# A change to a kernel

A Trainium2 kernel in raw Bass. Each change is traced through the code before it is run; then its result is given, and at the end why.

## The inputs

The reference program's inputs, by name, type and shape:

~~~text
x: float32 [64, 128, 128]
ctx_768: float32 [64, 77, 96]
L0_xattn_w_q: float32 [128, 1024]
L0_xattn_w_kv: float32 [96, 2048]
L0_xattn_w_out: float32 [1024, 128]
L0_xattn_b_out: float32 [128]
L0_ffn_router_w: float32 [8, 128]
L0_ffn_w1: float32 [8, 176, 128]
L0_ffn_w2: float32 [8, 128, 176]
L0_ffn_w3: float32 [8, 176, 128]
L0_ffn_sw1: float32 [176, 128]
L0_ffn_sw2: float32 [128, 176]
L0_ffn_sw3: float32 [176, 128]
~~~

## The kernel

This version passes the check below. Parts that the changes do not touch are left out, as marked.

~~~python
import numpy as np
import concourse.bass as bass
from concourse import mybir
from contextlib import ExitStack
NB, NQ, D = 64, 128, 128
NK, DC = 77, 96
H, DH = 16, 64
E, I = 8, 176
GB = 4
HK = H * NK
KR = 96
IC = I - 128
# ... lines 13 to 56 left out
S_AMAX, S_W13 = 9, 12
def program(nc, x_d, ctx_d, wq_d, wk_d, wv_d, wo_d, bo_d, rw_d, w1_d, w3_d, w2_d,
# ... lines 59 to 64 left out
    with stack:
# ... lines 66 to 179 left out
        names = ("ld_x0 ld_x1 ld_x2 ld_x3 ld_ctx0 ld_ctx1 ld_ctx2 ld_qk0 ld_qk1 ld_wv ld_wo ld_w1 ld_w3 ld_id "
                 "ld_w2e ld_w2 ld_kc ld_hc zs zx0 zx1 zx2 st_out "
                 "amax_zero amax_done amax_all m_turn m_low m_wide m_pow scale_step wv_lo_done "
                 "wo_hi_done wo_lo_done a_mm a_hi_done a_lo_done wv_hi_done half_set ones_set pt_zero "
                 "amax_f_done amax_f_all f_step w13_scaled w13_hi_done w13_lo_done w2_done hC_zero "
                 "s_S s_V s_G s_O s_PT s_out s_xT turn_hi turn_lo "
                 "a_G a_Vhi a_exp a_PThi a_Ohi a_xT a_cg a_cv a_x2h p_cv "
                 "d_max d_sub d_Vlo d_rec d_On d_PTlo d_res d_bn d_aggr d_cg d_tab d_step d_gate d_posy "
# ... lines 188 to 193 left out
        FIRST, LAST = -GB, NB + 1
# ... lines 195 to 204 left out
        def on(t, lo, hi):
            return lo <= t < hi
        def wait(eng, name, value):
            if value > 0:
                eng.wait_ge(s[name], value)
# ... lines 210 to 254 left out
        Y_TWO = LAST_TURN - LAST
# ... lines 256 to 279 left out
        def _(sp):
# ... lines 281 to 370 left out
            for t in range(1, LAST + 1):
# ... lines 372 to 386 left out
                if on(t, NB - GB + 2, LAST):
                    load_rows(t - NB + GB - 1)
            for n in range(NI + LAG + 2):
# ... lines 390 to 393 left out
                if n > 0:
                    clear_edges(LAST + n)
                if on(LAST + n - 8, LAST - 3, NB):
                    store_rows(LAST + n - 8)
# ... lines 398 to 401 left out
        def _(pool):
# ... lines 403 to 423 left out
            def place(c, t):
                now = xTm[:, (t + 1) % 2, :]
                at = kc[:, K_CAP:K_CAP + E] if c in P_START else base[:, c, :]
                pool.wait_ge(s["a_xT"], turn_count(t))
                step(pool.tensor_tensor(posx[:, :, :], now[:, T_RK:T_ALL].rearrange("p (b e) -> p b e", e=E),
                                        at.unsqueeze(1).broadcast_to([128, CB, E]), ALU.add))
                pool.tensor_tensor(base[:, c + 1, :], now[:, T_ALL:T_END], at, ALU.add).then_inc(s["p_base"], 1)
# ... lines 431 to 445 left out
            def scatters(t):
                b = t - S_SCATTER
                if on(b, 0, NB):
                    pool.wait_ge(s["p_pos"], b // CB + 1)
                    pool.wait_ge(s["p_x2lo"], b + 1)
                    if t > LAST:
# ... lines 452 to 455 left out
            def x2_rows(t):
                b = t - 4
                pool.wait_ge(s["p_rstd"], t + 2)
                pool.wait_ge(s["d_res"], b + 1)
# ... lines 460 to 492 left out
            def slot(t):
# ... lines 494 to 507 left out
                if on(t, 1, NB + 1):
# ... lines 509 to 511 left out
                    wait(pool, "d_res", t - 2)
# ... lines 513 to 539 left out
            for t in range(FIRST, LAST + 1):
# ... lines 541 to 544 left out
                if t == LAST:
# ... lines 546 to 561 left out
            for t in range(LAST + 1, TAIL + 1):
# ... lines 563 to 581 left out
        def _(act):
# ... lines 583 to 585 left out
                    act.wait_ge(s["ld_ctx2"], 16)
                wait(act, "s_G", 4 * (t + 4))
                act.activation(cg_hi[:, :], ctx_raw[:, ds((t + 4) * NK, GB * NK)], ACT.Copy).then_inc(s["a_cg"], 1)
            for q in range(4):
                act.wait_ge(s["a_mm"], q + 1)
                act.activation(a_hi[0:DC, q * 512:(q + 1) * 512], [*SB, QB[0]][q][0:DC, :], ACT.Copy,
                               scale=DH ** -0.5 / SX).then_inc(s["a_hi_done"], 1)
                if q == 1:
                    context_high(FIRST)
            act.wait_ge(s["ld_wv"], 16)
            act.activation(wv_hi[:, :], wv_raw, ACT.Copy).then_inc(s["wv_hi_done"], 1)
            def turn_out(t):
                lo, hi = turn_cols(t)
                act.wait_ge(s["s_xT"], turn_count(t))
                if lo == 0:
                    wait(act, "s_S", 3 * t)
                if hi >= T_RK:
                    wait(act, "p_lg", min(t - 6, NB))
                if hi == T_END:
                    wait(act, "p_base", PLACE_AT[t])
                act.activation(xTm[:, (t + 1) % 2, lo:hi], x_bank(t)[:, lo:hi], ACT.Copy).then_inc(s["a_xT"], 1)
            def x2_high(t):
                b = t - 4
                act.wait_ge(s["p_x2f"], b + 1)
                if b >= RING:
                    scattered(act, b - RING)
                    stored(act, b - RING)
                act.activation(x2cat[:, b % RING, 0:D], x2f[:, b % 2, :], ACT.Copy).then_inc(s["a_x2h"], 1)
            def slot(t):
                j = t % GB
                if on(t, -1, NB - 1):
                    wait(act, "s_V", 2 * t)
                    act.activation(cv_hi[:, (j + 1) % 2, :], ctx_raw[:, ds((t + 1) * NK, NK)], ACT.Copy).then_inc(s["a_cv"], 1)
                def v_high(k):
                    wait(act, "s_V", 2 * t + k + 1)
                    if k == 0:
                        wait(act, "s_O", 3 * (t - 1))
                    if t == 0:
                        act.wait_ge(s["scale_step"], 3)
                    act.activation(v_hi[0:NK, j % 2, 8 * k:8 * k + 8, 0:DH],
                                   WB[k][0:NK, :].rearrange("p (h n) -> p h n", h=8), ACT.Copy,
                                   scale=sc[0:NK, 6:7]).then_inc(s["a_Vhi"], 1)
                def exps(p):
                    lo, hi = SP[p]
                    wait(act, "d_sub", 3 * t + p + 1)
                    act.activation(P[:, j % 2, lo * NK:hi * NK], P[:, j % 2, lo * NK:hi * NK], ACT.Exp).then_inc(s["a_exp"], 1)
                def g_out(k):
                    wait(act, "s_G", 4 * (t + 4) + k + 1)
                    if k == 0 and j == 0:
                        wait(act, "s_S", 3 * t)
                    half_ = (t // GB + 1) % 2
                    act.activation(G[:, half_ * GB:half_ * GB + GB, 4 * j + k, :],
                                   g_bank(t, k).rearrange("p (b n) -> p b n", b=GB),
                                   ACT.Copy).then_inc(s["a_G"], 1)
                def pt_high(c):
                    wait(act, "s_PT", 4 * t + c + 1)
                    if c == 0:
                        wait(act, "s_O", 3 * (t - 1))
                        if t in (0, 1):
                            act.wait_ge(s["pt_zero"], 2)
                    act.activation(pt_hi[0:NK, j % 2, c * 512:(c + 1) * 512], QB[q_bank(j, c)][0:NK, :],
                                   ACT.Copy).then_inc(s["a_PThi"], 1)
                def O_high(k):
                    wait(act, "d_On", 3 * (t - 1) + k + 2)
                    wait(act, "turn_hi", 16 * (t - 1))
                    wait(act, "p_Olo", 2 * (t - 2) + k + 1)
                    half_ = slice(k * 512, (k + 1) * 512)
                    act.activation(O_hi[:, half_], O[:, (t + 1) % 2, half_], ACT.Copy).then_inc(s["a_Ohi"], 1)
                now, gon, old = on(t, 0, NB), on(t, FIRST, NB - GB), on(t, 1, NB + 1)
                if now:
                    v_high(0); v_high(1); exps(0); exps(1)
                if gon:
                    g_out(0)
# ... lines 659 to 685 stand in the diff
                                   scale=so[:, 3:4]).then_inc(s["wo_hi_done"], 1)
                if t in (S_W13, S_W13 + 2):
                    act.wait_ge(s["f_step"], 4)
                    raw, k = (w1_raw, 0) if t == S_W13 else (w3_raw, 1)
                    act.activation(raw, raw, ACT.Copy, scale=fs[:, 8 + k:9 + k]).then_inc(s["w13_scaled"], 1)
                if on(t, S_W13 + 1, S_W13 + 5):
                    w = 1 if t < S_W13 + 3 else 3
                    raw = w1_raw if w == 1 else w3_raw
                    act.wait_ge(s["w13_scaled"], 1 if w == 1 else 2)
                    if t in (S_W13 + 1, S_W13 + 3):
                        act.activation(w13A[w, "hi"][:, :], raw[:, 0:WE], ACT.Copy).then_inc(s["w13_hi_done"], 1)
                    else:
                        at = slice(0, CG) if w == 1 else slice(CG, 2 * CG)
                        act.activation(w13C["hi"][:, :, at], raw[:, WE:].rearrange("p (e n) -> p e n", n=CG),
                                       ACT.Copy).then_inc(s["w13_hi_done"], 1)
                if t == NB - 1:
                    act.wait_ge(s["ld_w2"], 48)
                    wait(act, "s_G", 4 * NB)
                    act.activation(w2[:, :], w2_raw[:, :], ACT.Copy, scale=fs[:, 10:11]).then_inc(s["w2_done"], 1)
            for t in range(FIRST, LAST):
                slot(t)
            def gate_C(n):
                wait(act, "f_C", n + 1)
                wait(act, "e_hC", n - 1)
                act.activation(siluC[0:IC, n % 2, :], WB[1][0:IC, :], ACT.Silu, scale=fs[0:IC, 11:12]).then_inc(s["g_sC"], 1)
            def gate_A(n):
                wait(act, "f_A", n + 1)
                wait(act, "e_hA", n - 1)
                act.activation(siluA[:, n % 2, :], SB[n % 2][:, :], ACT.Silu, scale=fs[:, 11:12]).then_inc(s["g_sA"], 1)
            def result_out(m):
                wait(act, "f_y", m + 1)
                if m >= 3:
                    act.wait_ge(s[f"st_y{m % 3}"], 16 * (m // 3))
                act.activation(ysb[:, m % 3, :], y_bank(m)[:, :], ACT.Copy).then_inc(s["g_y"], 1)
            for n in range(NI + LAG + 2):
                if on(n - LAG - 1, 0, NR):
                    result_out(n - LAG - 1)
                if n < NI:
                    gate_C(n)
                    gate_A(n)
                if LAST + n <= TAIL:
                    slot(LAST + n)
        @block.vector
        def _(dve):
            def first_context_low():
                dve.wait_ge(s["a_cg"], 1)
                dve.tensor_tensor(cg_lo[:, :], ctx_raw[:, 0:GB * NK], cg_hi[:, :].bitcast(F), ALU.subtract).then_inc(s["d_cg"], 1)
            def largest_of(k):
                dve.wait_ge(s["ld_wv" if k == 3 else f"ld_ctx{k}"], 16)
                if k == 3:
                    out, data = am3[0:DC, 1:2], wv_raw
                else:
                    out, data = amax[0:DC, k:k + 1], ctx_raw[:, CP[k][0] * NK:CP[k][1] * NK]
                dve.tensor_reduce(out, data, AX.X, ALU.max, apply_absolute_value=True).then_inc(s["amax_done"], 1)
            for q in range(4):
                dve.wait_ge(s["a_hi_done"], q + 1)
                dve.scalar_tensor_tensor(a_lo[0:DC, q * 512:(q + 1) * 512], [*SB, QB[0]][q][0:DC, :], DH ** -0.5 / SX,
                                         a_hi[0:DC, q * 512:(q + 1) * 512].bitcast(F), ALU.mult,
                                         ALU.subtract).then_inc(s["a_lo_done"], 1)
                if q == 0:
                    dve.wait_ge(s["amax_zero"], 1)
                    largest_of(0)
                if q == 1:
                    first_context_low()
                if q == 2:
                    largest_of(3)
            def largest_set():
                largest_of(1)
                dve.wait_ge(s["ld_wo"], 16)
                dve.tensor_reduce(am3[:, 2:3], wo_raw, AX.X, ALU.max, apply_absolute_value=True).then_inc(s["amax_done"], 1)
                largest_of(2)
                dve.wait_ge(s["amax_done"], 5)
                dve.tensor_reduce(am3[0:DC, 0:1], amax[0:DC, 0:3], AX.X, ALU.max).then_inc(s["amax_all"], 1)
            def powers(n):
# ... lines 760 to 764 left out
                dve.tensor_scalar(wide3[0:3, :].bitcast(U), low3[0:3, 1:2].bitcast(U).broadcast_to([3, 128]), 0x7F800000, None,
                                  ALU.bitwise_and).then_inc(s["m_wide"], 1)
# ... lines 767 to 787 left out
            def ffn_scales():
                dve.wait_ge(s["m_pow"], 2)
                dve.tensor_copy(fs[:, 0:3], WB[2][:, T_POW:T_POW + 3]).then_inc(s["f_step"], 1)
                dve.wait_ge(s["f_step"], 1)
                dve.reciprocal(fs[:, 4:7], fs[:, 0:3]).then_inc(s["f_step"], 1)
                dve.tensor_scalar(fs[:, 11:12], fs[:, 0:1], 1.0 / (WBOOST * SX), None, ALU.mult).then_inc(s["f_step"], 1)
                dve.wait_ge(s["f_step"], 3)
                dve.tensor_scalar(fs[:, 8:11], fs[:, 4:7], WBOOST, None, ALU.mult).then_inc(s["f_step"], 1)
                dve.tensor_scalar(fs[:, 12:13], fs[:, 4:5], 0.5 / (WBOOST * SX), None, ALU.mult).then_inc(s["f_step"], 1)
                dve.tensor_scalar(fs[:, 13:14], fs[:, 0:1], fs[:, 1:2], 2.0 / WBOOST, ALU.mult, ALU.mult).then_inc(s["f_step"], 1)
                dve.wait_ge(s["f_step"], 6)
                dve.tensor_scalar(fs[:, 14:15], fs[:, 13:14], fs[:, 2:3], None, ALU.mult).then_inc(s["f_step"], 1)
                dve.tensor_scalar(fs[:, 15:16], fs[:, 13:14], fs[:, 2:3], 1.0 / SX, ALU.mult, ALU.mult).then_inc(s["f_step"], 1)
                dve.wait_ge(s["f_step"], 8)
            def residual(t):
                wait(dve, "s_out", t - 1)
                wait(dve, "p_xb", t - 1)
                if t < NB:
                    wait(dve, "a_xT", turn_count(t))
                dve.scalar_tensor_tensor(X[:, t - 2, :], WB[2][:, 0:D], so[:, 4:5], xb[:, t % 2, :], ALU.mult,
                                         ALU.add).then_inc(s["d_res"], 1)
            def moments(t):
# ... lines 810 to 815 left out
                if two:
                    wait(dve, "d_res", t - 2)
# ... lines 818 to 884 left out
                if piece == 2:
                    step(dve.tensor_reduce(cum, below, AX.X, ALU.add))
                    step(dve.tensor_tensor(past, cums, iota.unsqueeze(2).broadcast_to([1, g, E]), ALU.is_le))
                if piece == 3:
                    step(dve.tensor_reduce(e_i, past, AX.X, ALU.add))
                    step(dve.tensor_tensor(past, past, cums, ALU.mult))
                if piece == 4:
                    step(dve.tensor_reduce(low_i, past, AX.X, ALU.max))
                    step(dve.tensor_tensor(row, iota, low_i, ALU.subtract))
                if piece == 5:
                    step(dve.tensor_scalar(row, row, float(GRAN), None, ALU.mult))
                    step(dve.tensor_scalar(tab[0:1, p, 0:g], e_i, 128.0, None, ALU.mult))
                if piece == 6:
                    step(dve.scalar_tensor_tensor(tab[0:1, p, m:m + g], e_i, float(CAP), row, ALU.mult, ALU.add))
                    step(dve.tensor_copy(tab[0:1, p, 2 * m:2 * m + E], base[0:1, c + 1, :]))
                if piece == 7:
                    step(dve.tensor_tensor(cnt, cum, n, ALU.subtract))
                    step(dve.scalar_tensor_tensor(cnt, cnt, float(GRAN), k[:, K_CAP:K_CAP + E], ALU.mult, ALU.subtract))
                if piece == 8:
                    step(dve.tensor_copy(step_e[:, 0:1], cnt[:, 0:1]))
                    dve.tensor_tensor(step_e[:, 1:E], cnt[:, 1:E], cnt[:, 0:E - 1], ALU.subtract).then_inc(s["d_tab"], 1)
                if piece == 9:
                    dve.wait_ge(s["d_tab"], p + 1)
                    step(dve.tensor_tensor(shift, flat.unsqueeze(2).broadcast_to([128, wide, E]),
                                           k[:, K_CAP:K_CAP + E].unsqueeze(1).broadcast_to([128, wide, E]), ALU.is_ge))
                if piece == 10:
                    step(dve.tensor_tensor(shift, shift, step_e.unsqueeze(1).broadcast_to([128, wide, E]), ALU.mult))
                if piece == 11:
                    step(dve.tensor_reduce(f[:, 0:wide], shift, AX.X, ALU.add))
                    dve.tensor_tensor(pos_y[:, lo:hi, :].rearrange("p c i -> p (c i)"), flat, f[:, 0:wide], ALU.add).then_inc(s["d_posy"], 1)
            def slot(t):
                j = t % GB
                def piece_max(p):
                    lo, hi = SP[p]
                    wait(dve, "s_S", 3 * t + p + 1)
                    dve.tensor_reduce(top[:, j % 2, lo:hi], SB[p][:, 0:(hi - lo) * NK].rearrange("p (h k) -> p h k", k=NK),
                                      AX.X, ALU.max).then_inc(s["d_max"], 1)
                def piece_sub(p):
                    lo, hi = SP[p]
                    wait(dve, "d_max", 3 * t + p + 1)
                    if p == 0:
                        wait(dve, "s_PT", 4 * (t - 1))
                        if t in (0, 1):
                            dve.wait_ge(s["wv_lo_done"], 1)
                    dve.tensor_tensor(P[:, j % 2, lo * NK:hi * NK].rearrange("p (h k) -> p h k", k=NK),
                                      SB[p][:, 0:(hi - lo) * NK].rearrange("p (h k) -> p h k", k=NK),
                                      top[:, j % 2, lo:hi].unsqueeze(2).broadcast_to([128, hi - lo, NK]),
                                      ALU.subtract).then_inc(s["d_sub"], 1)
                def v_low(k):
                    wait(dve, "a_Vhi", 2 * t + k + 1)
                    dve.scalar_tensor_tensor(v_lo[0:NK, j % 2, 8 * k:8 * k + 8, 0:DH],
                                             WB[k][0:NK, :].rearrange("p (h n) -> p h n", h=8), sc[0:NK, 6:7],
                                             v_hi[0:NK, j % 2, 8 * k:8 * k + 8, 0:DH], ALU.mult, ALU.subtract).then_inc(s["d_Vlo"], 1)
                def piece(p):
                    lo, hi = OP[p]
                    return SB[p][:, 0:(hi - lo) * (DH + 1)].rearrange("p (h n) -> p h n", n=DH + 1)
                def sums(p):
                    lo, hi = OP[p]
                    wait(dve, "s_O", 3 * (t - 1) + p + 1)
                    dve.reciprocal(rec[:, (j + 1) % 2, lo:hi].unsqueeze(2), piece(p)[:, :, DH:DH + 1]).then_inc(s["d_rec"], 1)
                def normed(p):
                    lo, hi = OP[p]
                    wait(dve, "d_rec", 3 * (t - 1) + p + 1)
                    wait(dve, "p_Olo", 2 * (t - 2))
                    dve.tensor_tensor(O[:, (j + 1) % 2, lo * DH:hi * DH].rearrange("p (h n) -> p h n", n=DH),
                                      piece(p)[:, :, 0:DH],
                                      rec[:, (j + 1) % 2, lo:hi].unsqueeze(2).broadcast_to([128, hi - lo, DH]),
                                      ALU.mult).then_inc(s["d_On"], 1)
                def pt_low(c):
                    wait(dve, "a_PThi", 4 * t + c + 1)
                    dve.tensor_tensor(pt_lo[0:NK, j % 2, c * 512:(c + 1) * 512], QB[q_bank(j, c)][0:NK, :],
                                      pt_hi[0:NK, j % 2, c * 512:(c + 1) * 512], ALU.subtract).then_inc(s["d_PTlo"], 1)
# ... lines 957 to 976 stand in the diff
                    moments(t)
                if t == -1:
                    largest_set()
                    powers(1)
                if t == 0:
                    ffn_largest(0)
                if t == 1:
                    dve.wait_ge(s["wo_hi_done"], 1)
                    dve.scalar_tensor_tensor(wo_lo[:, :, :], wo_raw.rearrange("p (c n) -> p c n", c=8), so[:, 3:4],
# ... lines 986 to 997 stand in the diff
            def turned(n):
                wait(dve, "f_T", n + 1)
                wait(dve, "f_B", n - 1)
                dve.tensor_copy(xT[:, n % 2, :, :].rearrange("p k n -> p (k n)"), QB[0][:, :].bitcast(HF)).then_inc(s["e_T"], 1)
            def hidden_C(n):
                wait(dve, "f_C", n + 1)
                wait(dve, "g_sC", n + 1)
                wait(dve, "f_y", n - HR + 1)
                if n < HR:
                    dve.wait_ge(s["hC_zero"], n + 1)
                dve.scalar_tensor_tensor(hC[0:IC, n % HR, :], WB[1][CG:CG + IC, :], fs[CG:CG + IC, 12:13], siluC[0:IC, n % 2, :],
                                         ALU.mult, ALU.mult).then_inc(s["e_hC"], 1)
            def hidden_A(n):
                wait(dve, "f_B", n + 1)
                wait(dve, "g_sA", n + 1)
                wait(dve, "f_y", n - HR + 1)
                dve.scalar_tensor_tensor(hA[:, n % HR, :], (SB[2], WB[0])[n % 2][:, :], fs[:, 12:13], siluA[:, n % 2, :],
                                         ALU.mult, ALU.mult).then_inc(s["e_hA"], 1)
            def X4(q):
                return X[:, q * GB:(q + 1) * GB, :].rearrange("p b n -> p (b n)")
            def shared_add(i):
                q = ORDER[i]
                wait(dve, "f_y", NR + i + 1)
                wait(dve, "e_add", max([u + 1 for u in (2 * q, 2 * q + 1) if add_at[u] < shared_at(q)], default=0))
                dve.scalar_tensor_tensor(X4(q), y_bank(NR + i)[:, :], fs[:, 14:15], X4(q), ALU.mult, ALU.add).then_inc(s["e_X"], 1)
            def add_gathered(u):
                q = u // 2
                if add_at[u] >= shared_at(q):
                    wait(dve, "e_X", ORDER.index(q) + 1)
                wait(dve, "e_add", u)
                if u < GATED:
                    wait(dve, "p_gate", GB * (u + 1))
                    last = dve.tensor_tensor(X4(q), X4(q), Yr[:, u % YR, :], ALU.add)
                else:
                    gathered(dve, u)
                    dve.wait_ge(s["d_gate"], q * GB // CB + 1)
                    for i in range(GB):
                        b, col = q * GB + i, u % 2 * CB + (q * GB + i) % CB
                        last = dve.scalar_tensor_tensor(X[:, b, :], Yr[:, u % YR, i * D:(i + 1) * D], best[:, b // CB, col:col + 1],
                                                        X[:, b, :], ALU.mult, ALU.add)
                last.then_inc(s["e_add"], 1)
            residual(LAST - 1)
            turned(0)
            for n in range(max(NI + LAG + 2, n_end)):
                if n + 1 < NR:
                    turned(n + 1)
                if n == 1:
                    moments(LAST + 1)
                if on(n - LAG - 1, NR, NI):
                    shared_add(n - LAG - 1 - NR)
                for u in range(2 * NS):
                    if add_at[u] == n:
                        add_gathered(u)
                if n < NI:
                    hidden_C(n)
                    hidden_A(n)
                if LAST + n <= TAIL:
                    slot(LAST + n)
                if n == 0:
                    residual(LAST)
        @block.tensor
        def _(pe):
            for q in range(4):
                pe.wait_ge(s["ld_qk0" if q == 0 else "ld_qk1"], 32)
                for i in range(4):
                    h = 4 * q + i
                    last = pe.matmul([*SB, QB[0]][q][0:DC, i * D:(i + 1) * D], wk_raw[:, h * DC:(h + 1) * DC],
                                     wq_raw[:, h * D:(h + 1) * D], start=True, stop=True)
                last.then_inc(s["a_mm"], 1)
            def three(out, w_hi, w_lo, m_hi, m_lo):
                pe.matmul(out, w_hi, m_hi, start=True, stop=False)
                pe.matmul(out, w_hi, m_lo, start=False, stop=False)
                return pe.matmul(out, w_lo, m_hi, start=False, stop=True)
            def project(t):
                if on(t, FIRST, NB - GB):
                    wait(pe, "a_G", 4 * (t + 4) + 1)
                wait(pe, "d_res", t - 2)
                if t == 2:
                    pe.wait_ge(s["wo_lo_done"], 1)
                wait(pe, "turn_hi", 16 * (t - 1))
                wait(pe, "turn_lo", 16 * (t - 1))
                for c in range(8):
                    pe.matmul(WB[2][:, 0:D], OT_hi[:, c, :], wo_hi[:, c, :], start=(c == 0), stop=False)
                    pe.matmul(WB[2][:, 0:D], OT_hi[:, c, :], wo_lo[:, c, :], start=False, stop=False)
                    last = pe.matmul(WB[2][:, 0:D], OT_lo[:, c, :], wo_hi[:, c, :], start=False, stop=(c == 7))
                last.then_inc(s["s_out"], 1)
            def turn(t):
                x, x2, lg, pre = turns(t)
                to = x_bank(t)
                if t < 2:
                    wait(pe, "a_G", 4 * (t + 4) + 1)
                if t == NB:
                    wait(pe, "d_PTlo", 4 * NB)
                if t > 62:
                    wait(pe, "a_xT", turn_count(t - 1))
                if x:
                    wait(pe, "p_xln", t + 2)
                    if t == -1:
                        pe.wait_ge(s["ld_id"], 48)
                    last = pe.transpose(to[:, 0:NQ], xln[:, (t + 1) % 2, :], ident[:, :])
                if x2:
                    wait(pe, "p_x2f", t - 3)
                    last = pe.transpose(to[:, T_X2:T_LG], x2f[:, t % 2, :], ident[:, :])
                if lg:
                    wait(pe, "a_xT", turn_count(t - 1))
                    last = pe.matmul(to[:, T_LG:T_RK], xTm[:, t % 2, T_X2:T_LG], rw[:, :], start=True, stop=True)
                if pre:
                    c = PLACE_AT[t]
                    if c == 0:
                        pe.wait_ge(s["ld_hc"], 16)
                    wait(pe, "p_M", c + 1)
                    flat = mh[:, :, :].rearrange("p b e -> p (b e)")
                    pe.matmul(to[:, T_RK:T_ALL], tri_h, flat, start=True, stop=False)
                    for i in range(1, CB):
                        pe.matmul(to[:, T_RK + i * E:T_ALL], one_h, flat[:, 0:(CB - i) * E], start=False, stop=(i == CB - 1))
                    for i in range(CB):
                        last = pe.matmul(to[:, T_ALL:T_END], one_h, mh[:, i, :], start=(i == 0), stop=(i == CB - 1))
                last.then_inc(s["s_xT"], 1)
# ... lines 1116 to 1125 stand in the diff
                def scores():
                    wait(pe, "a_xT", t + 1)
                    half_ = (t // GB) % 2
                    for p, (lo, hi) in enumerate(SP):
                        wait(pe, "a_G", 4 * (t - j) + (16 if t == 0 else hi))
                        wait(pe, "d_On", 3 * (t - 2) + p + 1)
                        pe.matmul(SB[p][:, 0:(hi - lo) * NK], xTm[:, j % 2, 0:NQ],
                                  G_flat[:, ds((half_ * GB + j) * HK + lo * NK, (hi - lo) * NK)],
                                  start=True, stop=True).then_inc(s["s_S"], 1)
                def values(k):
                    wait(pe, "p_cv", t + 1)
                    if k == 0:
                        wait(pe, "a_G", 4 * (t + 4) if on(t, FIRST, NB - GB) else 4 * NB)
                        if t >= NB - GB:
                            wait(pe, "d_Vlo", 2 * t)
                    if t == 0:
                        pe.wait_ge(s["wv_lo_done"], 1)
                        pe.wait_ge(s["a_G"], 16)
                    cols = slice(k * 512, (k + 1) * 512)
                    three(WB[k][0:NK, :], cv_hi[:, j % 2, :], cv_lo[:, j % 2, :], wv_hi[:, cols],
                          wv_lo[:, cols]).then_inc(s["s_V"], 1)
                def g_piece(k):
                    if k == 0:
                        pe.wait_ge(s["d_cg"], 1)
                        wait(pe, "p_cg", t // GB + 1)
                        wait(pe, "d_res", t - 2)
# ... lines 1152 to 1157 stand in the diff
                        if on(t, 0, NB):
                            wait(pe, "d_Vlo", 2 * t + k)
                        else:
                            wait(pe, "a_G", 4 * (t + 3) + k + 1)
                    elif t < 0:
                        pe.wait_ge(s["a_lo_done"], 4)
                        wait(pe, "a_G", 4 * (t + 2))
                    else:
                        wait(pe, "a_G", 4 * (t + 4) + 2)
                    h = 4 * j + k
                    three(g_bank(t, k), a_hi[0:DC, h * D:(h + 1) * D], a_lo[0:DC, h * D:(h + 1) * D],
                          cg_hi[:, :], cg_lo[:, :]).then_inc(s["s_G"], 1)
                def pv(p):
                    lo, hi = OP[p]
                    b = (j + 1) % 2
                    if on(t, 0, NB):
                        wait(pe, "d_sub", 3 * t + p + 1)
                    else:
                        wait(pe, "d_On", 3 * (t - 2) + p + 1)
                    if p == 0:
                        wait(pe, "d_PTlo", 4 * t)
                        wait(pe, "d_Vlo", 2 * t)
                        if t == 1:
                            pe.wait_ge(s["ones_set"], 2)
                    for i, h in enumerate(range(lo, hi)):
                        out = SB[p][:, i * (DH + 1):(i + 1) * (DH + 1)]
                        ph, pl = (w[0:KR, b, h * NQ:(h + 1) * NQ] for w in (pt_hi, pt_lo))
                        pe.matmul(out, ph, v_hi[:, b, h, :], start=True, stop=False)
                        pe.matmul(out, ph, v_lo[:, b, h, :], start=False, stop=False)
                        last = pe.matmul(out, pl, v_hi[:, b, h, :], start=False, stop=True)
                    last.then_inc(s["s_O"], 1)
                def p_turn(c):
                    wait(pe, "a_exp", 3 * t + (1, 2, 2, 3)[c])
                    wait(pe, "d_PTlo", 4 * t + (-1, 0, 1, 2)[c])
                    for i in range(4):
                        h = 4 * c + i
                        last = pe.transpose(QB[q_bank(j, c)][0:NK, i * NQ:(i + 1) * NQ],
                                            P[:, j % 2, h * NK:(h + 1) * NK], ident[:, :])
                    last.then_inc(s["s_PT"], 1)
                now, gon, old = on(t, 0, NB), on(t, FIRST, NB - GB), on(t, 1, NB + 1)
                if now:
                    scores(); values(0); values(1)
                if gon:
                    g_piece(0)
# ... lines 1202 to 1225 stand in the diff
                if t == S_AMAX + 2:
                    amax_spread(2)
            for t in range(FIRST, LAST):
                slot(t)
            def rows_turn(n):
                rows_loaded(pe, n)
                if n == 0:
                    pe.wait_ge(s["d_PTlo"], 4 * NB)
                wait(pe, "e_T", n)
                to = QB[0][:, :].bitcast(HF)
                for k in range(2):
                    for i in range(GB):
                        last = pe.transpose(to[:, k * NT + i * NQ:k * NT + (i + 1) * NQ], rows_in(n)[:, i, k * D:(k + 1) * D], hid_h)
                last.then_inc(s["f_T"], 1)
            def pieces(n):
                if n >= NR:
                    return [(0, NT, E * 128)]
                p = part_of(n)
                first = 2 * (n - first_of(p))
                if first == 0:
                    pe.wait_ge(s["d_tab"], p + 1)
                at = nc.values_load_multi_w_load_instructions(tab[0:1, p, first:first + 2], engines=(mybir.EngineType.PE,),
                                                              min_val=0, max_val=E * 128)[1]
                return [(q * GRAN, GRAN, v) for q, v in enumerate(at)]
            wC = {k: w13C[k][:, :, :].rearrange("p e n -> p (e n)") for k in ("hi", "lo")}
            def up(to, w_hi, w_lo, n, pieces_n):
                x = xT[:, n % 2, :, :] if n < NR else turned_in(n)
                for lo, size, at in pieces_n:
                    x_hi, x_lo = x[:, 0, lo:lo + size], x[:, 1, lo:lo + size]
                    last = three(to[:, lo:lo + size], w_hi[:, ds(at, 128)], w_lo[:, ds(at, 128)], x_hi, x_lo)
                return last
            def up_C(n, pieces_n):
                if n < NR:
                    wait(pe, "e_T", n + 1)
                else:
                    rows_loaded(pe, n)
                if n == 0:
                    pe.wait_ge(s["d_Vlo"], 2 * NB)
                    pe.wait_ge(s["w13_lo_done"], 4)
                wait(pe, "g_sC", n)
                wait(pe, "e_hC", n)
                up(WB[1], wC["hi"], wC["lo"], n, pieces_n).then_inc(s["f_C"], 1)
            def up_A(n, pieces_n):
                if n == 0:
                    pe.wait_ge(s["d_On"], 3 * NB)
                wait(pe, "g_sA", n - 1)
                up(SB[n % 2], w13A[1, "hi"], w13A[1, "lo"], n, pieces_n).then_inc(s["f_A"], 1)
            def up_B(n, pieces_n):
                wait(pe, "e_hA", n - 1)
                up((SB[2], WB[0])[n % 2], w13A[3, "hi"], w13A[3, "lo"], n, pieces_n).then_inc(s["f_B"], 1)
            def down(m, pieces_m):
                if m == 0:
                    pe.wait_ge(s["d_res"], NB)
                    pe.wait_ge(s["w2_done"], 1)
                if m == Y_TWO + 1:
                    pe.wait_ge(s["a_xT"], turn_count(LAST_TURN))
                before = m - 1 if m <= Y_TWO else m - 2
                y_out(pe, min(before, NR - 1))
                wait(pe, "e_X", before + 1 - NR)
                for name in ("e_hC", "e_hA"):
                    wait(pe, name, m + 1)
                for i in range(GB):
                    at = pieces_m[i * NQ // pieces_m[0][1]][2]
                    rows = slice(i * NQ, (i + 1) * NQ)
                    out = y_bank(m)[:, i * D:(i + 1) * D]
                    r = m % HR
                    pe.matmul(out, hA[:, r, rows], w2[:, ds(at, 128)], start=True, stop=False)
                    last = pe.matmul(out, hC[:, r, rows], w2[:, WE:2 * WE][:, ds(at, 128)], start=False, stop=True)
                last.then_inc(s["f_y"], 1)
            pcs = {0: pieces(0)}
            rows_turn(0)
            for n in range(NI + LAG):
# ... lines 1298 to 1303 left out
                if n == 0:
                    project(LAST)
                if n < LAG and any(turns(LAST + n)):
                    turn(LAST + n)
# ... lines 1308 to 1311 left out
                if n >= LAG and any(turns(LAST + n)):
                    turn(LAST + n)
# ... lines 1314 to 1361 left out
~~~

## The check

Each version is built for the chip and then run in the instruction-level simulator with its race detector on. The run must end, and the outputs must be finite and agree with the reference within bounds. A version can fail by a data race, a semaphore race, a deadlock, NaN or inf, wrong values, a read of memory that it has not written, or a refusal by the build. The simulator fills memory that was never written with NaN and refuses most reads of bytes that still belong to an earlier tile.

## Change 1, to the kernel above

~~~diff
--- before.py
+++ after.py
@@ -659,27 +659,21 @@
                 if now:
                     exps(2)
                 if now:
-                    pt_high(0)
+                    pt_high(0); pt_high(1)
                 if gon:
-                    g_out(1)
-                if now:
-                    pt_high(1)
-                if gon:
-                    g_out(2)
+                    g_out(1); g_out(2)
                 if old:
                     O_high(0); O_high(1)
                 if any(turns(t)):
                     turn_out(t)
                 if now:
-                    pt_high(2)
-                if on(t - 4, 0, NB):
-                    x2_high(t)
-                if now:
-                    pt_high(3)
+                    pt_high(2); pt_high(3)
                 if on(t + 1, FIRST, NB - GB) and j == GB - 1:
                     context_high(t + 1)
                 if gon:
                     g_out(3)
+                if on(t - 4, 0, NB):
+                    x2_high(t)
                 if t == 0:
                     act.wait_ge(s["scale_step"], 6)
                     act.activation(wo_hi[:, :, :], wo_raw.rearrange("p (c n) -> p c n", c=8), ACT.Copy,
@@ -957,20 +951,16 @@
                 if t == 0:
                     scales()
                 if on(t, 0, NB):
-                    piece_max(0); piece_max(1); piece_sub(0)
-                if on(t, 3, LAST):
-                    residual(t - 1)
-                if on(t, 0, NB):
-                    piece_max(2); piece_sub(1); piece_sub(2)
+                    piece_max(0); piece_max(1); piece_sub(0); piece_max(2); piece_sub(1); piece_sub(2)
                 if on(t, 0, NB):
                     v_low(0); v_low(1)
-                if on(t, 1, NB + 1):
-                    sums(0); sums(1); normed(0); sums(2); normed(1); normed(2)
                 for c, k in CHOOSE_AT.get(t, []):
                     choose(c, k)
                 for p in range(NP):
                     if t in TAB_AT[p]:
                         tables(p, TAB_AT[p].index(t))
+                if on(t, 1, NB + 1):
+                    sums(0); sums(1); normed(0); sums(2); normed(1); normed(2)
                 if on(t, 0, NB):
                     pt_low(0); pt_low(1)
                 if on(t, -2, LAST + 1):
@@ -986,12 +976,14 @@
                                              wo_hi[:, :, :], ALU.mult, ALU.subtract).then_inc(s["wo_lo_done"], 1)
                 if on(t, 2, S_AMAX + 1):
                     ffn_largest(t - 1)
+                if on(t, 2, LAST - 1):
+                    residual(t)
+                if on(t, 0, NB):
+                    pt_low(2); pt_low(3)
                 if t == S_AMAX + 1:
                     powers(2)
                 if t == S_AMAX + 2:
                     ffn_scales()
-                if on(t, 0, NB):
-                    pt_low(2); pt_low(3)
             for t in range(FIRST, LAST):
                 slot(t)
             dve.wait_ge(s["s_O"], 3 * NB)
@@ -1116,10 +1108,12 @@
             def amax_turn(n, of, ready):
                 pe.wait_ge(s[ready], 1)
                 wait(pe, "a_xT", turn_count(-1 if n == 1 else S_AMAX + 1))
+                wait(pe, "d_res", 0 if n == 1 else S_AMAX)
                 pe.transpose(WB[2][0:3, T_AMAX:T_AMAX + 128], of[:, 0:3], ident[:, :]).then_inc(s["m_turn"], 1)
             def amax_spread(n):
                 pe.wait_ge(s["m_wide"], n)
                 wait(pe, "a_xT", turn_count(-1 if n == 1 else S_AMAX + 2))
+                wait(pe, "d_res", 0 if n == 1 else S_AMAX + 1)
                 pe.matmul(WB[2][:, T_POW:T_POW + 3], wide3[0:3, :], ident[0:3, 0:3], start=True, stop=True).then_inc(s["m_pow"], 1)
             def slot(t):
                 j = t % GB
@@ -1152,6 +1146,10 @@
                         wait(pe, "a_G", 4 * (t + 3) + 1)
                         if t == 0:
                             pe.wait_ge(s["scale_step"], 1)
+                        if t == S_AMAX + 2:
+                            pe.wait_ge(s["m_wide"], 2)
+                        if t == S_AMAX + 3:
+                            pe.wait_ge(s["f_step"], 1)
                         if t < 0:
                             pe.wait_ge(s["a_lo_done"], t - FIRST + 1)
                     elif k < 3:
@@ -1202,24 +1200,19 @@
                 if old:
                     pv(0); pv(1); pv(2)
                 if now:
-                    p_turn(0)
+                    p_turn(0); p_turn(1)
                 if gon:
-                    g_piece(1)
-                if now:
-                    p_turn(1)
-                if gon:
-                    g_piece(2)
+                    g_piece(1); g_piece(2)
                 if on(t, 2, LAST):
                     project(t)
+                if gon:
+                    g_piece(3)
                 if any(turns(t)):
                     turn(t)
                 if now:
                     p_turn(2); p_turn(3)
                 if t == -1:
                     amax_turn(1, am3, "amax_all")
-                if gon:
-                    g_piece(3)
-                if t == -1:
                     amax_spread(1)
                 if t == S_AMAX + 1:
                     amax_turn(2, am3_f, "amax_f_all")
~~~

### Trace

1. The diff in order.
 - ACT first hunk: `pt_high(0); pt_high(1)` and `g_out(1); g_out(2)` are grouped, and `x2_high(t)` moves behind `pt_high(3)`, `context_high` and `g_out(3)`. QB, WB, x2cat; a_PThi, a_G, a_x2h.
 - DVE first hunk: `residual(t - 1)` leaves the early part of the slot; `sums`/`normed` move behind `choose` and `tables`. SB, rec, O; d_rec, d_On, d_res.
 - DVE second hunk: `residual(t)` for `on(t, 2, LAST - 1)` comes before `pt_low(2); pt_low(3)`, and these come before `powers(2)` and `ffn_scales`. WB[2], X, d_PTlo.
 - PE: d_res waits in `amax_turn` and `amax_spread`, and m_wide / f_step waits in `g_piece(0)`.
 - PE slot: `p_turn(0); p_turn(1)` and `g_piece(1); g_piece(2)` grouped, `g_piece(3)` before `turn(t)`, `amax_spread(1)` right after `amax_turn(1)`.

2. Is each residual still issued once? LAST = 65. The old calls at t = 3..64 gave residual(2)..residual(63); the new ones at t = 2..63 give the same. `residual(LAST - 1)` = 64 and `residual(LAST)` = 65 remain. That is 64 increments, d_res = t-1 after residual(t), and the order is unchanged, so every d_res threshold keeps its meaning.

3. Does residual(t) in slot t hang? It waits s_out >= t-1, which is project(t) (project starts at t = 2), p_xb >= t-1, and a_xT >= turn_count(t). PE issues project(t) and turn(t) before p_turn(2); ACT issues `turn_out(t)` before `pt_high(2)`. The next DVE item, `pt_low(2)`, already needed a_PThi 4t+3, which follows turn_out(t) and so project(t). Nothing upstream of those two engine steps is therefore new.
 For p_xb: Pool's block `on(t, 1, NB + 1)` waits d_res t-2, matching an xb write into the half last read by residual(t-1). The p_xb writer itself is left out. The count t-1 would then belong to Pool slot t-1, ahead of the slot-t work behind p_Olo. The visible counts are consistent.

4. What does turn(t) need from DVE in slot t? It waits p_xln t+2 and p_x2f t-3; x2_rows waits d_res t-3, which is residual(t-2). `moments(t)` stands after pt_low(1) and before residual(t), and its wait d_res t-2 is residual(t-1), done in slot t-1. At t = 2 that value is 0. At t = 63 it is 61, residual(62).

5. Can normed behind choose and tables close a cycle? O_high waits d_On 3(t-1)+k+2, project waits turn_hi/turn_lo 16(t-1), then turn(t) and a_xT follow. If a choose or table piece in slot t waited for something derived from turn_out(t), DVE would block ahead of the normed that feeds it. The old order, with normed first, would tolerate this. The printed table pieces 2 to 11 wait only on `d_tab`, and step presumably on DVE's own count; pieces 0 and 1, choose, CHOOSE_AT and TAB_AT are left out. This is an open risk, with no printed line that makes the cycle.

6. WB[2] at a middle trip, t = 20. g_piece(0) waits d_res 18 = residual(19), which had waited a_xT turn_count(19). project(20) waits a_G 97, so g_out(0) has read the bank. turn(20) follows project on PE; matmuls complete in program order per the Trainium skill's TensorE page. residual(20) reads after both s_out and a_xT of turn 20. In slot 21 g_piece(0) waits d_res 19 = residual(20). No two engines meet in the bank.
 First trip: at t = 2, d_res is 0, but scores(2) waits a_xT 3, that is turns -1, 0, 1. Last: project(64) waits d_res 62 = residual(63). turn(64) waits `d_PTlo` 4*NB, so it is in another bank, and residual(64) needs no a_xT.

7. The scale turns in WB[2]. Formerly residual(10) ran in slot 11, behind powers(2), so g_piece(0) at t = 11 was held by d_res 9. Now residual(10) precedes powers(2), so that protection is gone. Does a line replace it?
 - Slot 10: amax_turn(2) waits d_res 9 = residual(10), so its write cannot meet that read. DVE reaches residual(10) before powers(2), so no hang.
 - Slot 11: `pe.wait_ge(s["m_wide"], 2)` holds g_piece(0) until the second wide value exists, made from data taken out of WB[2].
 - End of slot 11: amax_spread(2) waits d_res 10 = residual(11). DVE issues that and pt_low(2), pt_low(3) before ffn_scales.
 - Slot 12: `f_step` 1 is the completion of the copy of `WB[2][:, T_POW:T_POW + 3]`, so g_piece(0) cannot write in this bank while that copy reads it.
 With n = 1 the new value is 0 and `wait` skips it; slot 0 keeps scale_step 1. The gap is filled at both turns.

8. g_piece(3) earlier. For t >= 0 it waits a_G 4(t+4)+2, so g_out(0) and g_out(1) are done. That fits a bank shared with k = 1 (WB[0], freed by d_Vlo 2t+1). ACT reaches g_out(1) after pt_high(1), whose p_turn(1) needs only d_PTlo 4t, last slot's total. values(0) of slot t+1 waits a_G 4(t+5), so all four copies come first. For t < 0 the wait is a_lo_done 4 and a_G 4(t+2), unaffected by the place in the slot; g_bank is left out.

9. QB grouping. p_turn(c) waits d_PTlo 4t-1, 4t, 4t+1, 4t+2: each reuses the bank of two pieces earlier. At t = 5 p_turn(1) waits 20 (slot 4's pt_low(3)) and p_turn(3) waits 22 (pt_low(1)). DVE issues pt_low(0), pt_low(1) ahead of residual(5). ACT's turn_out stands between pt_high(1) and pt_high(2), and PE's turn between p_turn(1) and p_turn(2); the orders agree.

10. Slot -1: turn(-1) waits a_G 13, ACT then copies it and g_out(3) follows. amax_spread(1) waits m_wide 1; DVE's powers(1) needs only m_turn, given by the preceding instruction. scales() comes later, at t = 0.

11. x2_high later: it now waits behind pt_high(3) and g_out(3). pt_high(3) adds pt_low(1), next to the pt_low(0) already needed by pt_high(2). g_out(3) adds g_piece(3), now before turn. x2f's halves alternate by b % 2; Pool's low part, counted by p_x2lo, depends on a_x2h by its nature, though its lines are left out. No printed wait of PE or DVE inside the slot asks for a_x2h.

12. Weighing: d_res counts, bank WB[2], QB reuse and slot order all close. The riskiest new access is g_piece(0) at t = 11 and 12 in WB[2], the bank of the scale data; the m_wide 2 and f_step 1 waits close it. What could fail is a deadlock through choose or tables ahead of normed, resting on unprinted schedules. The forecast is that the version passes.

Verdict before the run: it passes the check (chance of passing: 75 in 100).

### Result

The version passed the check. It also gave the right result on a Trainium2 chip.

## Why change 1 passed

A near version failed with a data race:

~~~text
PsumBankConflict: PSUM bank conflict (core 0): PE WRITE(W2) and the earlier DVE READ(W2) both use PSUM bank 7, partitions 0-31, and nothing orders them: the earlier instruction is DVE instruction #272 and engine PE is only synchronized with DVE instructions through #267.
[cut]
~~~

From that version to this one:

~~~diff
--- before.py
+++ after.py
@@ -1109,8 +1109,10 @@
                 pe.wait_ge(s[ready], 1)
                 wait(pe, "a_xT", turn_count(-1 if n == 1 else S_AMAX + 1))
+                wait(pe, "d_res", 0 if n == 1 else S_AMAX)
                 pe.transpose(WB[2][0:3, T_AMAX:T_AMAX + 128], of[:, 0:3], ident[:, :]).then_inc(s["m_turn"], 1)
             def amax_spread(n):
                 pe.wait_ge(s["m_wide"], n)
                 wait(pe, "a_xT", turn_count(-1 if n == 1 else S_AMAX + 2))
+                wait(pe, "d_res", 0 if n == 1 else S_AMAX + 1)
                 pe.matmul(WB[2][:, T_POW:T_POW + 3], wide3[0:3, :], ident[0:3, 0:3], start=True, stop=True).then_inc(s["m_pow"], 1)
             def slot(t):
~~~

The place most easily broken is bank `WB[2]` when the second `amax_turn` and `amax_spread` write it. Before the change, `residual(10)` ran in DVE slot 11, behind `powers(2)` of slot 10, and `residual(11)` in slot 12, behind `ffn_scales` of slot 11. Those need the two PE writes first (`dve.wait_ge(s["m_pow"], 2)` is printed; the wait in `powers` is left out), so DVE's own order kept the residual reads behind them.

Now `residual(t)` precedes both calls in its slot, and its read of `WB[2][:, 0:D]` may still run when PE writes other columns. With S_AMAX = 9, `wait(pe, "d_res", 0 if n == 1 else S_AMAX)` asks for 9, the completion of `residual(10)`; `S_AMAX + 1` asks for 10, `residual(11)`.

The near version lacks exactly these two lines, and its message names an unordered PE write and DVE read in bank 7. The pair is likely `amax_turn(2)` and `residual(10)`: the transpose writes `WB[2][0:3, ...]`, within partitions 0-31. Rule, from the PSUM skill page: two engines on one bank and quadrant must be ordered, even at disjoint columns.

The trace in hindsight. Step 7 decided it: it saw that moving the residual removed an ordering and matched d_res 9 and 10 to `residual(10)` and `residual(11)`. False: step 8, "needs only d_PTlo 4t": `p_turn(1)` also waits `a_exp` 3t+2, which ACT issues earlier in the slot, so the conclusion stands. Step 10's "powers(1) needs only m_turn" rests on left-out lines, as do the bank claims in steps 6 and 8 and the p_xb writer in step 3. Step 5's open doubt, a cycle through `choose` or `tables` ahead of `normed`, is settled for this build by the pass in the simulator and the right result on a chip.

To carry over. When a PSUM read moves ahead of an instruction on its own queue that waits for another engine's write to the same bank and quadrant, check that the writer is now ordered behind that read, for example by a wait for its completion count or for that of a later compute instruction of the same engine, even if the columns are disjoint.
